# A change to a kernel

A Trainium2 kernel in Tile. Each change is traced through the code before it is run; then its result is given, and at the end why.

## The inputs

From the reference program:

~~~python
kernel_name = 'mk_gnn_resnorm_d1_gnn_r8_608c05'
~~~

The reference program's inputs, by name, type and shape:

~~~text
x: float32 [6250, 256]
src: int32 [200000]
dst: int32 [200000]
L0_gnn_W_gc: float32 [256, 256]
L0_gnn_b_gc: float32 [256]
L0_gnn_W_res: float32 [256, 256]
L0_gnn_b_res: float32 [256]
L0_gnn_Wg: float32 [256, 64]
L0_gnn_bg: float32 [64]
L0_gnn_w1: float32 [64, 256, 512]
L0_gnn_b1: float32 [64, 512]
L0_gnn_w2: float32 [64, 512, 256]
L0_gnn_b2: float32 [64, 256]
L0_gnn_gamma: float32 [256]
L0_gnn_beta: float32 [256]
~~~

## The kernel

This version passes the check below. Parts that the changes do not touch are left out, as marked.

~~~python
from contextlib import ExitStack
import concourse.bass as bass
import concourse.tile as tile
from concourse import mybir
from concourse.bass import ds
from concourse.masks import make_identity
from concourse._compat import with_exitstack
F32 = mybir.dt.float32
F32R = mybir.dt.float32r
BF16 = mybir.dt.bfloat16
FP16 = mybir.dt.float16
I32 = mybir.dt.int32
U16 = mybir.dt.uint16
# ... lines 14 to 20 left out
PSUM = bass.MemoryType.PSUM
DRAM = bass.MemoryType.DRAM
DVE_E = mybir.EngineType.DVE
# ... lines 24 to 26 left out
N = 6250
TP = 125
NT = N // TP
D = 256
# ... lines 31 to 36 left out
NGR = 1568
NGU = -(-NE // 128)
WIN = 128
WIDE = WIN + 4
ACW = N + WIN
# ... lines 42 to 44 left out
UNIT = 0.25
UNIT_CODE, CLASS_CODE = 13 << 2, 8 << 2
NU = -(-NT // 3)
# ... lines 48 to 53 left out
HAVE = [max(r for r, s in SIZES if s > 128 * k) for k in range(1, MOST)]
ENDS = [r + sum(min(r, h) for h in HAVE) for r in HAVE]
COLS = E + sum(HAVE)
FULL = CAP // 128
# ... lines 58 to 64 stand in the diff
SYNCED = mybir.DependencyInfo(mybir.DependencyClass.Sync, mybir.DependencyReason.DATA)
def _node(g):
    return N * min(1.0, g * 128 / NE) ** 2
def _plan():
# ... lines 69 to 74 left out
    def fits(g, k, w, n):
        return span(g + (n - 1) * k, k) <= w and spread(g, (n - 1) * k) + 1.0 + w <= WIDE and span(g, n * k) <= WIN
    def cost(k, w, n):
        te = (13.8 + n * k * (0.027 + 0.0071 * w)) / 0.83
        ve = (4.0 + n * (0.19 + k * (0.105 + 0.0089 * w))) / 0.8
        return max(te, ve, (8.5 + n * 0.35) / 0.83)
    dense, g, us = [], 0, 10.0
    while us < (NGU - g) * 1.45:
# ... lines 83 to 108 left out
DENSE, GATHER = _plan()
GD = GATHER[0][0]
ND = len(DENSE)
WMAX = max(c[2] for c in DENSE)
NPM = -(-max(c[3] for c in DENSE) // 8) * 8
NC = ND + len(GATHER)
PAIRS = 8
# ... lines 116 to 125 left out
def gnn_moe_kernel(ctx, tc, x_in, x_turned, src, dst, bases, nexts, firsts, parts, lasts, runs, W_gc, b_gc, W_res, b_res, Wg, bg, w1, b1, w2, b2,
                   gamma, beta, out):
    nc = tc.nc
    V, S, G, T = nc.vector, nc.scalar, nc.gpsimd, nc.tensor
    def floor_div(o, v, by):
        V.tensor_scalar(o, v, 1.0 / by, 0.5 / by - 0.5, op0=ALU.mult, op1=ALU.add)
        V.tensor_scalar(o, o, MAGIC, MAGIC, op0=ALU.add, op1=ALU.subtract)
# ... lines 133 to 142 left out
    def f32(ap):
        return ap.bitcast(F32)
# ... lines 145 to 151 left out
    const = ctx.enter_context(tc.tile_pool(name="const", bufs=1))
    ident = const.tile([128, 128], F32, name="ident")
    make_identity(nc, ident)
    iota_f = const.tile([128, 128], F32, name="iota_f")
    G.iota(iota_f, pattern=[[1, 128]], base=0, channel_multiplier=0,
           allow_small_or_imprecise_dtypes=True)
# ... lines 158 to 162 left out
    pidx = const.tile([128, 1], F32, name="pidx")
    G.iota(pidx, pattern=[[0, 1]], base=0, channel_multiplier=1,
           allow_small_or_imprecise_dtypes=True)
# ... lines 166 to 179 left out
    w_gc = picked.bitcast(F32)[:, :2 * D].rearrange("p (k d) -> p k d", k=2)
    with tc.tile_pool(name="edges", bufs=1) as ep, \
            tc.tile_pool(name="ps_s", bufs=1, space=PSUM) as ps_s, \
            tc.tile_pool(name="ps_g", bufs=1, space=PSUM) as ps_g, ExitStack() as later:
# ... lines 184 to 186 left out
        place_in = ep.tile([128, NQ * PAIRS], U16, name="place_in")
        floor_in = ep.tile([128, TP, 2], U16, name="floor_in")
        keyg = ep.tile([128, NGR - GD], FP16, name="keyg")
        okc = ep.tile([128, ND], F32, name="okc")
        places = ep.tile([ND, NPM], I32, name="places")
        base_i = ep.tile([1, NC], I32, name="base_i")
        step_i = ep.tile([1, ND], I32, name="step_i")
        shift = ep.tile([128, NC + 1], F32, name="shift")
        okd = ep.tile([128, 1], F32, name="okd")
        s_out = ep.tile([TP, NT], F32, name="s_out")
        some = ep.tile([1, 1], I32, name="some")
        redo = ep.tile([1, 1], I32, name="redo")
        wipe = ep.tile([1, 1], I32, name="wipe")
        redo_f = ep.tile([1, 1], F32, name="redo_f")
        some_f = ep.tile([1, 1], F32, name="some_f")
        def pairs(t, c0, n, m):
            return t[:, c0:c0 + n].rearrange("p (c r) -> p c r", r=2)[:, :, None, :] \
                .to_broadcast([128, n // 2, m, 2])
        def hot_pairs(o, t, c0, n, m):
            V.tensor_tensor(o, pairs(t, c0, n, m),
# ... lines 207 to 213 stand in the diff
            return pair_of[t // 2][:, t % 2, :]
        banks = [ps_s.tile([128, 512], F32, name=f"sm{i}") for i in range(2)]
        spare_bank = ps_g.tile([128, 512], F32, name="spare", tag="pg")
        def projected(t0, bank, w):
            to = bank[:TP, :].rearrange("p (u d) -> p u d", u=2)
            for u in range(2):
                for k in range(2):
                    T.matmul(to[:, u, :], quad_of[(t0 + u) // 4][:, (t0 + u) % 4, k, :], w[:, k, :], start=(k == 0), stop=(k == 1))
            return to
        manual = later.enter_context(ExitStack())
        manual.enter_context(tc.manual_schedule())
        nmis = ep.tile([128, 3], F32, name="nmis")
        held_by = nmis[:, 2:3]
        off_place = ep.tile([1, 1], F32, name="off_place")
        with tc.tile_pool(name="late", bufs=1) as lp, tc.tile_pool(name="both", bufs=2) as bp, \
                tc.tile_pool(name="deg", bufs=1) as dp, tc.tile_pool(name="hot", bufs=2) as hp, \
                tc.tile_pool(name="ps_deg", bufs=1, space=PSUM) as ps_deg, \
                tc.tile_pool(name="ps_a", bufs=2, space=PSUM) as ps_a:
# ... lines 232 to 240 left out
            srcf = dp.tile([128, NGR], F32, name="srcf")
            CG, NOW = 56, 64
            HEAD = 3 * CG
# ... lines 244 to 250 left out
            part = dp.tile([128, 2, ND], F32, name="part")
            G.dma_start(out=part, in_=parts.rearrange("p (k c) -> p k c", k=2))
# ... lines 253 to 255 left out
            G.dma_start(out=following[:, :GD], in_=nexts.to_broadcast([128, GD]))
            w_res = dp.tile([128, 2, D], F32, name="w_res")
            def x_quad(q):
                n = min(4, NT - 4 * q)
# ... lines 260 to 269 stand in the diff
            rows_w = dp.tile([128, 2, ND], F32, name="rows_w")
            a, wides = 0, []
            for c, (g0, k, w, n) in enumerate(DENSE):
                if c == ND - 1 or DENSE[c + 1][2] != w:
                    G.memset(wide[:, DENSE[a][0]:g0 + k * n], float(w - 1))
                    wides.append((DENSE[a][0], g0 + k * n, w))
                    S.activation(rows_w[:, 0, a:c + 1], ones[:, a:c + 1], AF.Copy, scale=float(w - 1))
                    a = c + 1
            S.activation(rows_w[:, 1, :], rows_w[:, 0, :], AF.Copy, scale=-1.0, bias=float(WIDE - 1))
# ... lines 279 to 282 left out
            G.tensor_scalar(held_by, pidx, float(NE % 128), float(NE // 128 - GD), op0=ALU.is_lt, op1=ALU.add)
            G.memset(zeros, 0.0)
            if GD % PAIRS:
# ... lines 286 to 331 left out
            run = dp.tile([128, NC], F32, name="run")
# ... lines 333 to 357 left out
            def off_windows():
                V.tensor_scalar(away[:, 1, :], okc, float(WIDE - 1), None, op0=ALU.is_gt)
                V.tensor_tensor(away[:, 3, :], first[:, 1:ND + 1], first[:, :ND], ALU.subtract)
                V.tensor_scalar(away[:, 3, :], away[:, 3, :], float(WIN - 1), None, op0=ALU.is_gt)
                V.tensor_tensor(away[:, 2, :], run[:, :ND], first[:, :ND], ALU.is_gt)
            def off_limits():
                V.tensor_tensor(limits[:, 0, :], limits[:, 0, :], run[0:1, :], ALU.is_gt)
                V.tensor_tensor(limits[:, 1, :], limits[:, 1, :], run[0:1, :], ALU.is_lt)
                V.tensor_reduce(off_place, limits.rearrange("p k c -> p (k c)"), AX.X, ALU.max)
            def placed():
# ... lines 368 to 370 left out
                pp = ps_a.tile([ND, 128], F32, name="pp", tag="pt")
                T.transpose(pp, clip, ident)
                V.tensor_tensor_scan(risen, ones[:ND, :NPM], pp[:, :NPM], 0.0, op0=ALU.mult, op1=ALU.max)
                V.tensor_copy(places, risen)
            degp = ps_deg.tile([128, LEVELS, 2], F32, name="degp")
            V.memset(degp, 0.0)
            def residual(t0):
                pr = projected(t0, ps_a.tile([128, 512], F32, name="pr"), w_res)
# ... lines 379 to 384 stand in the diff
                8: lambda: V.tensor_tensor(kd, dstf[:, :GD], base, ALU.subtract),
                10: lambda: V.scalar_tensor_tensor(kc, kd, 0.0, upmost, op0=ALU.max, op1=ALU.min),
                12: lambda: V.tensor_tensor(unfit, kc, kd, ALU.not_equal),
                16: lambda: S.activation(kd, unfit, AF.Copy, accum_out=nmis[:, 0:1]),
                17: lambda: S.activation(mf[:, :GD], unfit, AF.Copy, scale=-4.0 * FAR, bias=4.0 * FAR),
                18: lambda: V.tensor_scalar(past, keyg, 0.0, None, op0=ALU.is_ge),
                20: lambda: V.scalar_tensor_tensor(fit, keyg, float(WIN), past, op0=ALU.is_lt, op1=ALU.mult),
                21: lambda: S.activation(past, fit, AF.Copy, accum_out=nmis[:, 1:2]),
                22: lambda: S.activation(mf[:, GD:], fit, AF.Copy, scale=FAR),
                24: lambda: G.dma_start(out=mis_dram, in_=mf),
# ... lines 395 to 400 stand in the diff
                V.tensor_tensor(hot_row, pairs(code, c0, CG, LEVELS),
                                floors[:, None, :, :].to_broadcast([128, CG // 2, LEVELS, 2]), ALU.max)
                hot_col = hp.tile([128, CG // 2, NT, 2], BF16, name="hot_col")
                V.tensor_tensor(hot_col, pairs(hi_b, c0, CG, NT),
                                tiles_2[:, None, :, :].to_broadcast([128, CG // 2, NT, 2]), ALU.is_equal)
                bytes_of = hot_row.bitcast(FP8).rearrange("p c m (r b) -> p c m r b", r=2)
                if i == 2:
                    split(HEAD, NGR)
                    G.tensor_tensor(following[:, :GD], following[:, :GD], base, ALU.subtract)
                    V.scalar_tensor_tensor(upmost, following[:, :GD], 0.0, wide, op0=ALU.add, op1=ALU.min)
                    past_1 = kd_all.bitcast(BF16)
                    V.tensor_scalar(past_1, hi_b[:, :NQ * PAIRS], 2.0 * NU, None, op0=ALU.is_ge)
                    V.scalar_tensor_tensor(third, hi_b[:, :NQ * PAIRS], 4.0 * NU, past_1, op0=ALU.is_ge, op1=ALU.add, saturate=False)
                    class_in = upper.bitcast(BF16)[:, :NQ * PAIRS]
                    V.tensor_scalar(class_in, third, float(CLASS_CODE), float((1 << 8) + UNIT_CODE), op0=ALU.mult, op1=ALU.add)
                    V.scalar_tensor_tensor(place_in, lo_t[:, :NQ * PAIRS], 256.0, class_in, op0=ALU.mult, op1=ALU.add)
                    V.scalar_tensor_tensor(past_1, third, -2.0 * NU, hi_b[:, :NQ * PAIRS], op0=ALU.mult, op1=ALU.add)
                    for g, h, w in wides:
                        S.activation(wide[:, g:h], past_1[:, g:h], AF.Copy, scale=0.5 * w)
# ... lines 420 to 425 left out
                    nc.sync.dma_start(out=bgate, in_=bcast_rows(bg, TP))
                if i == 8:
                    G.tensor_tensor(bsum, bsum, bres, ALU.add)
                if i in masks:
# ... lines 430 to 441 stand in the diff
                    nc.scalar.dma_start(out=z_dram[6272:ACW, :], in_=zeros[:ACW - 6272, :])
                if i % 3 == 2 and 5 <= i <= 23:
                    r = (i - 2) // 3 * 7
                    nc.scalar.dma_start(out=z_dram[0:6272, :].rearrange("(p r) d -> p r d", p=128)[:, r - 7:r, :],
# ... lines 446 to 449 left out
                if i == 7:
                    S.activation(keyg[:, NGU - GD:], dstf[:, NGU:], AF.Copy)
                if i == NGR // CG - 1:
# ... lines 453 to 457 left out
            V.tensor_tensor(rise[:, 1:, :], dsb[:, 1:, :], dsb[:, :LEVELS - 1, :], ALU.subtract)
            V.tensor_mul(rise[:, 1:, :], rise[:, 1:, :], steps[:, :LEVELS - 1, :])
            level = dsb[:, 1:, 1]
            V.tensor_tensor(level, rise[:, 1:, 1], rise[:, :LEVELS - 1, 1], ALU.subtract)
# ... lines 462 to 468 stand in the diff
            V.tensor_scalar_max(s_out, pd, 1.0)
            S.activation(s_out, s_out, AF.Sqrt)
            off_windows()
            V.reciprocal(s_out, s_out)
# ... lines 473 to 476 left out
            V.tensor_scalar(okc, okc, pidx, None, op0=ALU.is_ge)
            pdm = ps_a.tile([128, 128], F32, name="pdm", tag="pt")
            T.transpose(pdm, bad.to_broadcast([128, 128]), ident)
            V.tensor_reduce(okd, pdm, AX.X, ALU.max)
            V.tensor_scalar(okd, okd, 0.0, None, op0=ALU.is_equal)
            V.tensor_scalar(okc, okc, okd, None, op0=ALU.mult)
            V.tensor_tensor(key[:, NOW:GD], kc[:, NOW:], wide[:, NOW:], ALU.add)
        V.tensor_scalar(below_b, iota_f[:TP, :TP], pidx[:TP], None, op0=ALU.is_gt, saturate=False)
        V.tensor_copy(ident_1[:, :TP], ident[:TP, :TP], saturate=False)
        V.tensor_scalar(ident_1[:, TP:], pidx[:TP], 0.0, None, op0=ALU.is_ge, saturate=False)
        def one_of(o, eb, n):
            V.tensor_tensor(o, eb[:, :, :, None].to_broadcast([TP, n, 2, E]),
                            iota_f[:TP, None, None, :E].to_broadcast([TP, n, 2, E]), ALU.is_equal)
        def ranked(o, tmp, pick, rk, n):
            first = V.tensor_tensor(tmp, pick, rk[:, :, None, :].to_broadcast([TP, n, 2, E]), ALU.mult).ins
            with nc.allow_low_precision(reason="whole numbers up to 124"):
# ... lines 493 to 497 left out
        with tc.tile_pool(name="xs", bufs=1) as xs, tc.tile_pool(name="hotg", bufs=2) as hg, \
                tc.tile_pool(name="res", bufs=1) as rsp, tc.tile_pool(name="rows", bufs=1) as rp, \
                tc.tile_pool(name="hotc", bufs=3) as hc, tc.tile_pool(name="cnt", bufs=1) as cp, \
# ... lines 501 to 508 stand in the diff
            NR = 8
            ring = []
            for i in range(NR):
                r = rp.tile([128, 2 * D + 2], F32R, name=f"r{i}")
# ... lines 513 to 518 stand in the diff
            def add_rows(pg, r, hot, first, last):
                T.matmul(pg, hot, r[:, D:], start=first, stop=False)
                T.matmul(pg[:, :D], hot, r[:, :D], start=False, stop=last)
            def rows_of(col, name):
                to = rsp.tile([WIN, WIN], F32, name=name)
                V.tensor_scalar(to, iota_f, shift[:, col:col + 1], None, op0=ALU.is_equal)
                return to
            def sums_done(res, c):
                row = nc.values_load(base_i[0:1, c:c + 1], engines=(SP_E,), min_val=0, max_val=N,
                                     skip_runtime_bounds_check_because="at most N")
                nc.sync.dma_start(out=z_dram[ds(row, WIN), :], in_=res)
            ends_met = {}
            live = {"carry": []}
# ... lines 532 to 550 stand in the diff
                if p not in held_rows:
                    return
                rows = held_rows.pop(p)
                bank = ps_c.tile([128, 512], F32, name="pc")[:TP].rearrange("p (u d) -> p u d", u=2)
# ... lines 555 to 562 stand in the diff
            def zero_rows(r):
                rows = y_dram[0:128 * YR, :].rearrange("(p r) d -> p r d", p=128)[:, r:r + 1, :] if r < YR else \
                    y_dram[128 * YR:2 * N, :].rearrange("(p r) d -> p r d", r=1)
                nc.sync.dma_start(out=rows, in_=h_dram[N:N + 1, :D].to_broadcast([rows.shape[0], D])
                                  .rearrange("p (r d) -> p r d", r=1))
            def left_edges():
# ... lines 569 to 571 left out
                pn = banks[1][0:1, :128]
                T.transpose(pn, nmis[:, 0:1], ident)
                spare = xs.tile([TP, 2], F32, name="s_in")
                nm, again = spare[0:1, 0:1], spare[0:1, 1:2]
                V.tensor_reduce(nm, pn, AX.X, ALU.max)
                V.tensor_scalar(again, nm, 1.0, off_place, op0=ALU.add, op1=ALU.max)
                V.tensor_scalar(redo_f, again, 1.0, None, op0=ALU.min)
                V.tensor_scalar(nm, nm, 1.0, float(NGU), op0=ALU.add, op1=ALU.mult)
# ... lines 580 to 589 stand in the diff
            def lo_of(q):
                if q < NQ:
                    lo = lo_bufs[q % 3]
                    V.tensor_tensor(lo[:, :, :TP, :], pairs(place_in, q * PAIRS, PAIRS, TP),
                                    floor_in[:, None, :, :].to_broadcast([128, PAIRS // 2, TP, 2]), ALU.max)
                    los[q] = lo.bitcast(WIDE8).rearrange("p c m (r b) -> p c m r b", r=2)
            def hot_of(q):
                if q < NQ:
                    m = NU * max(DENSE[groups[g][0]][2] for g in range(q * PAIRS, min(q * PAIRS + PAIRS, GD)))
                    hots[q] = hc.tile([128, PAIRS // 2, m, 2], BF16, name="hotk", padded_shape=[128, PAIRS // 2, NU * WMAX, 2])
                    hot_pairs(hots[q], key, q * PAIRS, PAIRS, m)
            making = {1: lo_of, 5: hot_of}
            def put_in(to, pc):
                return S.activation(to, pc, AF.Copy, scale=1.0 / UNIT)
            def apart(c, i, t0, t1):
                b, u = t0 // NU, t0 % NU
                each = words[c % 2].bitcast(U8).rearrange("p u (w f) -> p u w f", f=4)
                S.activation(counts[:, t0:t1, :], each[:TP, u:u + t1 - t0, :WIN, b], AF.Copy,
                             accum_out=read_sums[:, 6 * c + i:6 * c + i + 1])
# ... lines 609 to 618 stand in the diff
                    if j % 8 == 0:
# ... lines 620 to 626 stand in the diff
                    if c == 0 and j == 0:
                        live["puts"].append(put_in(words[0][:, :, :w], pc).ins)
                    else:
                        if j == 0:
                            step = nc.values_load(step_i[0:1, c:c + 1], engines=(DVE_E,), min_val=0, max_val=WIN - 1,
                                                  skip_runtime_bounds_check_because="clipped to the window")
                            put = put_in(words[c % 2][:, :, 1:w], pc[:, :, 1:])
                            to, had = words[c % 2][:, :, 0:1], words[(c - 1) % 2][:, :, ds(step, 1)]
                        else:
                            put = put_in(words[c % 2][:, :, 1:][:, :, ds(at, w - 1)], pc[:, :, 1:])
                            to = had = words[c % 2][:, :, ds(at, 1)]
                        for a in live["adds"]:
                            tc.declare_no_dep(put.ins, a, reason="other columns of the window")
                        live["carry"].append((to, pc[:, :, 0:1], had, j))
                        live["puts"].append(put.ins)
                if r in making:
                    making[r](g // PAIRS + 2)
                if i == k - 1 and j == n - 1:
                    carried(0)
            def carried(but):
                while len(live["carry"]) > but:
                    to, more, had, j = live["carry"].pop(0)
                    add = V.scalar_tensor_tensor(to, more, 1.0 / UNIT, had, op0=ALU.mult, op1=ALU.add).ins
                    tc.add_manual_dep(add, live["puts"][j].name, SYNCED, reason="its bank, and the column of the part in front")
                    for a in live["puts"][j + 1:]:
                        tc.declare_no_dep(add, a, reason="columns behind it")
                    live["adds"].append(add)
            def multiply(c, t):
                sm, ok = banks[c % 2], okc[:, c:c + 1]
                T.matmul(sm, counts[:, t, :], hrow(t), start=(t == 0), stop=(t == NT - 1))
                if t % 12 == 7 and 0 <= 4 * (c - 1) + t // 12 <= YR:
                    zero_rows(4 * (c - 1) + t // 12)
                if t == 1:
                    nc.sync.dma_start(out=row_sums.bitcast(I32), in_=words[c % 2][TP:TP + 1, :, :WIN])
                if t == 24:
                    V.tensor_copy(row_sums, row_sums.bitcast(I32))
                if t == 30:
                    live["resd"] = rsp.tile([WIN, D + 2], F32, name="resd")
                    by = banks[(c + 1) % 2][:, 2 * D - 2:]
                    T.matmul(by, row_sums, two, start=True, stop=True)
                    S.activation(live["resd"][:, D:], by, AF.Copy, scale=ok)
                    S.copy(all_sums[:, c:c + 1], by[:, 0:1])
                if (c, t) == (ND - 1, 36):
                    read_right()
                if t == 3 and c:
                    taken(c - 1)
                if (c, t) == (ND - 1, NT - 1):
                    taken(c)
            def read_right():
# ... lines 676 to 678 left out
                bank = banks[ND % 2]
# ... lines 680 to 708 left out
            def x_make(z, xr, n, rows_x):
# ... lines 710 to 716 left out
                def scaled(u):
# ... lines 718 to 752 left out
            def x_rank(bank, n, toi, ranks, counted, picks):
# ... lines 754 to 765 left out
                def summed():
                    live["ranked"] = ranked(ranks, tmp, pick, bank[:TP, :n * E].rearrange("p (t e) -> p t e", t=n), n)
                def copied():
                    c = S.copy(counted, turned[:, :, TP]).ins
                    tc.add_manual_dep(c, live["ranked"].name, SYNCED, reason="one bank, one engine at a time")
                    S.copy(picks, turned[:, :, :TP], saturate=False)
# ... lines 772 to 782 left out
                    return
                live["x"] = (t0, *x_load(node_rows(z_dram, t0, 2), node_rows(r_dram, t0, 2), 2))
            def x_step(c, t):
                bank = banks[(c + 1) % 2]
# ... lines 787 to 793 stand in the diff
                if u in makes and live.get("steps"):
                    live["steps"].pop(0)()
                if u == turn:
                    now = live.pop("x", None)
                    if now:
                        live["xT"] = (now[0], x_turn(bank, now[2], 2))
                    if c and (c, t) != (ND - 1, 30):
                        x_next(c)
                if u == logits and "xT" in live:
                    x_logits(bank, live["xT"][1], 2)
                if u == tops[0] and "xT" in live:
                    t0 = live.pop("xT")[0]
                    live["steps"] = x_top(bank, 2, top[:, t0:t0 + 2, :], topi[:, t0:t0 + 2, :])
                    live["at_x"] = t0
                if u in tops and live.get("steps"):
                    live["steps"].pop(0)()
                if u == ranks[0] and "at_x" in live:
                    t0 = live.pop("at_x")
                    live["steps"] = x_rank(bank, 2, topi[:, t0:t0 + 2, :], rank_in[:, :, t0:t0 + 2],
                                           count_in[:, t0:t0 + 2], pick_t[:, t0:t0 + 2, :])
                for _ in range(ranks.count(u)):
                    if live.get("steps"):
                        live["steps"].pop(0)()
            def begin_rows():
                first_rows()
            def dense():
                made_of = 1
                cuts = [0, 9, NU, NU + 9, 2 * NU, 2 * NU + 8, NT]
# ... lines 822 to 831 left out
                g, n = 0, DENSE[0][1] * DENSE[0][3]
                for g in range(n):
                    yield 0.3, lambda g=g: count(g)
                    if g % 2 and made_of < NT:
                        yield 1.4, lambda t=made_of: both(t)
                        made_of += 2
                for p in range(6):
                    yield 0.0, lambda p=p: apart(0, p, cuts[p], cuts[p + 1])
# ... lines 840 to 853 stand in the diff
                                yield 0.0, lambda d=d, p=p: apart(d, p, cuts[p], cuts[p + 1])
                        if c == 0 and made_of <= NT + 1:
                            yield 1.4, lambda t=made_of: both(t)
                            made_of += 2
                            if made_of > NT + 1:
# ... lines 859 to 867 stand in the diff
            lead = sum(us for us, _ in work[:before_rows]) + LEAD
            every = (sum(us for us, _ in work) - lead - 5.0) / len(rows)
            batch = {}
            def hot_rows(n):
                if n >= len(rows):
                    return
                i, g = rows[n]
                m = min(HB, GATHER[i][0] + GATHER[i][1] - g)
                hot = hg.tile([128, HB, WIN], F32R, name="hot")
                V.tensor_tensor(hot[:, :m, :], keyg[:, g - GD:g - GD + m, None].to_broadcast([128, m, WIN]),
                                iota_f[:, None, :].to_broadcast([128, m, WIN]), ALU.is_equal)
                for u in range(m):
                    batch[n + u] = (hot[:, u, :], n + m if u == 0 else None)
            def gather(n):
                i, g = rows[n]
                g0, k = GATHER[i]
                if g == g0:
                    live["pg"] = ps_g.tile([WIN, D + 2], F32, name="pg", padded_shape=[WIN, 512])
                hot, further = batch.pop(n)
# ... lines 887 to 919 left out
            n_redo = nc.values_load(redo, min_val=0, max_val=1,
                                    skip_runtime_bounds_check_because="a flag")
            ge = later.enter_context(tc.tile_pool(name="gen", bufs=1))
            again = later.enter_context(tc.For_i(0, n_redo, 1))
            n_wipe = nc.values_load(wipe, min_val=0, max_val=1,
                                     skip_runtime_bounds_check_because="a flag")
            with tc.For_i(0, n_wipe, 1):
                for a, b in ((0, 6272), (6272, ACW)):
                    p = 128 if a == 0 else b - a
                    rows = z_dram[a:b, :].rearrange("(p r) d -> p r d", p=p)
                    nc.sync.dma_start(out=rows, in_=h_dram[N:N + 1, None, :D + 2].to_broadcast([p, (b - a) // p, D + 2]))
            n_groups = nc.values_load(some, min_val=0, max_val=NGU,
                                      skip_runtime_bounds_check_because="all groups or none")
            with tc.For_i(0, n_groups, 1) as gi:
# ... lines 934 to 962 left out
                n_win = nc.values_load(numi, min_val=0, max_val=N // WIN + 1,
                                       skip_runtime_bounds_check_because="counted from the node numbers")
                with tc.For_i(0, n_win, 1):
                    at = ge.tile([128, 1], F32, name="at")
# ... lines 967 to 971 left out
                    hot = hg.tile([128, WIN], F32R, name="hot_e", tag="hot", padded_shape=[128, HB * WIN])
# ... lines 973 to 978 left out
            with tc.For_i(0, NT, 1) as ti:
# ... lines 980 to 985 left out
                most = ge.tile([TP, 1, 2], F32, name="most")
# ... lines 987 to 1031 left out
    before = rt.tile([128, NT + 1], F32, name="before")
# ... lines 1033 to 1038 left out
    G.iota(dump, pattern=[[128, COLS]], base=2 * N + 1, channel_multiplier=1,
           allow_small_or_imprecise_dtypes=True)
# ... lines 1041 to 1070 left out
        S.activation(q_p, q, AF.Copy, scale=digit[:, j:j + 1])
# ... lines 1072 to 1100 left out
        V.scalar_tensor_tensor(idp, idf, 0.0, dump, op0=ALU.is_equal, op1=ALU.mult)
# ... lines 1102 to 1125 left out
    def bases(o, before, n, name):
        hi = rt.tile([128, n], F32, name=name + "_hi")
        floor_div(hi, before, 128)
        lo = rt.tile([128, n], F32, name=name + "_lo")
# ... lines 1130 to 1136 left out
    def slots(o, n, ranks):
# ... lines 1138 to 1142 left out
        carry = past[:, :, o:o + n]
        V.tensor_scalar(carry, s, 128.0, None, op0=ALU.is_ge)
# ... lines 1145 to 1218 left out
        V.max(out=best[:, t, :], in_=logit[:, t, :])
        V.max_index(out=besti[:, t, :], in_max=best[:, t, :], in_values=logit[:, t, :])
# ... lines 1221 to 1224 left out
    both = rt.tile([TP, NB, E], BF16, name="both")
# ... lines 1226 to 1253 left out
    V.scalar_tensor_tensor(scr, own_p, own, lower, op0=ALU.is_equal, op1=ALU.mult, accum_out=place)
# ... lines 1255 to 1257 left out
        V.scalar_tensor_tensor(first_b, place, float(h), first_b if k else place, op0=ALU.min, op1=ALU.add)
    first_m = rt.tile([128, 2], BF16, name="first_m")
    V.tensor_scalar(first_m, part_of, first_b, None, op0=ALU.mult)
# ... lines 1261 to 1266 left out
    T.matmul(order_p, number, at_place, start=True, stop=True)
# ... lines 1268 to 1274 left out
        V.scalar_tensor_tensor(lack, past, float(c), lack if k else blk, op0=ALU.is_ge, op1=ALU.add)
    col = rt.tile([TP, 2, NT], F32, name="col")
    V.scalar_tensor_tensor(col, past, 1.0, blk, op0=ALU.add, op1=ALU.add)
    V.scalar_tensor_tensor(col, lack, float(MOST), col, op0=ALU.is_lt, op1=ALU.mult)
# ... lines 1279 to 1290 left out
    def layer_weights(at, engines=(SP_E,)):
        er = nc.values_load(at, engines=engines, min_val=0, max_val=E - 1,
                            skip_runtime_bounds_check_because="an expert")
# ... lines 1294 to 1296 left out
    def layer_bias(at, er=None):
        if er is None:
            er = nc.values_load(at, engines=(DVE_E,), min_val=0, max_val=E - 1,
                                skip_runtime_bounds_check_because="an expert")
# ... lines 1301 to 1306 left out
    def second_weights(at):
        er = nc.values_load(at, engines=(SP_E,), min_val=0, max_val=E - 1,
                            skip_runtime_bounds_check_because="an expert")
# ... lines 1310 to 1343 left out
    V.tensor_scalar(g1, g2, 1.0, None, op0=ALU.add)
# ... lines 1345 to 1370 left out
    with tc.tile_pool(name="ex", bufs=2) as xp, \
            tc.tile_pool(name="ps_t", bufs=1, space=PSUM) as ps_t, \
            tc.tile_pool(name="ps_h", bufs=4, space=PSUM) as ps_h, \
            tc.tile_pool(name="ps_y", bufs=2, space=PSUM) as ps_y:
        written = []
        def free_of_last(w):
            written.append(w)
            if len(written) > AHEAD:
                for u in written[-AHEAD:-1]:
                    tc.declare_no_dep(w, u, reason="different rows of y_dram")
                tc.add_manual_dep(w, written[-AHEAD - 1].name, SYNCED, reason="the fourth write before")
# ... lines 1382 to 1432 left out
            py = ps_y.tile([128, D], F32, name="py")
# ... lines 1434 to 1442 left out
                py = ps_y.tile([128, D], F32, name="py")
# ... lines 1444 to 1454 left out
        def columns(tab, e):
# ... lines 1456 to 1459 left out
        def slotted():
            rows = [rows_in(columns(ids, e), slots_of_turn[e]) for e in range(EARLY)]
            xgTs = [turned_in(rows[0], slots_of_turn[0])]
            for e in range(-1, E):
# ... lines 1464 to 1472 left out
                if e >= 0:
                    alone = turns[e] not in beside and turns[e] not in beside.values()
                    to = columns(dest, e)
# ... lines 1476 to 1482 left out
                if e % 4 == 0 and e < NT:
                    xs = x[:, e:min(e + 4, NT), :]
# ... lines 1485 to 1504 left out
        with tc.manual_schedule(engines={PE_E, ACT_E, DVE_E, SP_E}):
# ... lines 1506 to 1508 left out
        n_left = nc.values_load(nleft, min_val=0, max_val=1,
                                skip_runtime_bounds_check_because="a flag")
        with tc.For_i(0, n_left, 1), tc.tile_pool(name="all", bufs=1) as ap:
            with tc.For_i(0, E, 1) as r:
# ... lines 1513 to 1524 left out
                with tc.For_i(0, FULL, 1) as i:
                    idc = xp.tile([128, 1], I32, name="idc")
                    V.tensor_copy(idc, ids8[:, ds(i, 1)])
                    to = xp.tile([128, 1], I32, name="toc")
# ... lines 1529 to 1531 left out
    with tc.tile_pool(name="fin", bufs=1) as fp, tc.tile_pool(name="gat", bufs=7) as gp, \
            tc.tile_pool(name="fl", bufs=2) as fl, \
            tc.tile_pool(name="ps_m", bufs=1, space=PSUM) as ps_m, \
            tc.tile_pool(name="ps_f", bufs=6, space=PSUM) as ps_f, tc.manual_schedule():
# ... lines 1536 to 1568 left out
        scale = fp.tile([TP, D], F32, name="scale")
        V.scalar_tensor_tensor(scale, pv, 1.0 / N, msq, op0=ALU.mult, op1=ALU.subtract)
        V.tensor_scalar(scale, scale, 0.0, BN_EPS, op0=ALU.max, op1=ALU.add)
# ... lines 1572 to 1578 left out
        part = {}
# ... lines 1580 to 1584 left out
        def scaled(t0, n):
            xs = x[:, t0:t0 + n, :]
# ... lines 1587 to 1606 left out
        def rows_out(t0, n):
# ... lines 1608 to 1611 left out
            here = n - n * 2 // 5 if t0 < NT - 4 else n // 2
# ... lines 1613 to 1628 left out
def kernel(**inputs):
# ... lines 1630 to 1636 left out
    def put(name, a):
        arrays[f"in_{name}_dram"] = a
        args.append(nc.dram_tensor(f"in_{name}_dram", a.shape, _mybir.dt.from_np(a.dtype), kind="ExternalInput").ap())
# ... lines 1640 to 1676 left out
~~~

## The check

Each version is built for the chip and then run in the instruction-level simulator with its race detector on. The run must end, and the outputs must be finite and agree with the reference within bounds. A version can fail by a data race, a semaphore race, a deadlock, NaN or inf, wrong values, a read of memory that it has not written, or a refusal by the build. The simulator fills memory that was never written with NaN and refuses most reads of bytes that still belong to an earlier tile. Tile gives a tile its slot at its first write; tiles of one tag take their slots in the order in which the code first writes them, while other ready work may be reordered; a deadlock over slots is found when the kernel is built.

## Change 1, to the kernel above

~~~diff
--- before.py
+++ after.py
@@ -58,7 +58,7 @@
 STEP = 16384.0
 AHEAD = 4
 EARLY = 4
-OPENING, SECOND = 48, 80
+OPENING, SECOND = 48, 112
 LEVELS = 64
 def _place(r):
     return r + sum(min(r, h) for h in HAVE), 1 + sum(r < h for h in HAVE), next(s for a, s in SIZES if r < a)
@@ -207,7 +207,14 @@
                             iota_2[:, None, :m, :].to_broadcast([128, n // 2, m, 2]), ALU.is_equal)
         QUADS = -(-NT // 4)
         KEPT = NT // 2 - QUADS
-        pair_of = {p: ep.tile([TP, 2, 2 * D], F32R, name=f"h{p}", tag=f"h{p}") for p in range(KEPT)}
+        EARLY_P = KEPT
+        early_p = [ep.tile([TP, 2, 2, D], F32, name=f"p{j}", tag=f"h{j}") for j in range(EARLY_P // 2)]
+        pair_of = {}
+        def new_pair(p):
+            to = p + EARLY_P // 2 if p < KEPT - EARLY_P // 2 else p - KEPT + EARLY_P // 2 if p < KEPT else p
+            pair_of[p] = ep.tile([TP, 2, 2 * D], F32R, name=f"h{p}", tag=f"h{to}")
+        for p in range(KEPT - EARLY_P // 2):
+            new_pair(p)
         quad_of = [ep.tile([128, 4, 2, TP], F32, name=f"x{q}", tag=f"h{KEPT + q}", padded_shape=[128, 4, 2, 128])
                    for q in range(QUADS)]
         def hrow(t):
@@ -260,10 +267,11 @@
                 nc.sync.dma_start(out=quad_of[q][:, :n], in_=x_turned[:, 8 * q * TP:(8 * q + 2 * n) * TP]
                                   .rearrange("p (t k n) -> p t k n", t=n, k=2))
             x_quad(0)
+            nc.sync.dma_start(out=w_gc, in_=W_gc.rearrange("(k p) d -> p k d", p=128))
+            x_quad(1)
             nc.sync.dma_start(out=w_res, in_=W_res.rearrange("(k p) d -> p k d", p=128))
-            for q in range(1, QUADS):
+            for q in range(2, QUADS):
                 x_quad(q)
-            nc.sync.dma_start(out=w_gc, in_=W_gc.rearrange("(k p) d -> p k d", p=128))
             wide = dp.tile([128, GD], FP16, name="wide")
             upmost = dp.tile([128, GD], FP16, name="upmost")
             past = upmost[:, :NGR - GD]
@@ -379,6 +387,10 @@
                 rx = bp.tile([TP, 2, D], F32, name="rx")
                 S.copy(rx, pr)
                 node_dma(nc.sync, False, rx, node_rows(r_dram, t0, 2))
+            def ahead_of_degrees(p):
+                pr = projected(2 * p, ps_a.tile([128, 512], F32, name="pr"), w_gc)
+                S.copy(early_p[p // 2][:, p % 2], pr)
+            jobs = {-1: range(0, 1), 0: range(1, 4), 2: range(4, EARLY_P - 1), NGR // CG - 2: range(EARLY_P - 1, EARLY_P)}
             dstf = lp.tile([128, NGR], F32, name="dstf", tag="dst")
             mf = lp.tile([128, NGR], F32, name="mf", tag="b")
             masks = {
@@ -395,6 +407,8 @@
             }
             off = [(S.activation, (keyg[:, g0 - GD:g0 - GD + k], dstf[:, g0:g0 + k], AF.Identity),
                     neg[:, ND + c:ND + c + 1]) for c, (g0, k) in enumerate(GATHER)]
+            for p in jobs[-1]:
+                ahead_of_degrees(p)
             for i in range(NGR // CG):
                 c0 = i * CG
                 hot_row = hp.tile([128, CG // 2, LEVELS, 2], U16, name="hot_row")
@@ -430,12 +444,18 @@
                     masks[i]()
                 if i == 10:
                     placed()
+                if i == 2:
+                    for p in jobs[2]:
+                        ahead_of_degrees(p)
                 for c in range(CG):
                     r = c % 2
                     T.matmul(degp[64 * r:64 * r + NT], hot_col[:, c // 2, :, r],
                              bytes_of[:, c // 2, :, r, :], start=(c0 + c < 2), stop=(c0 + c >= NGR - 2))
                 if 0 < i <= NT // 2:
                     residual(2 * i - 2)
+                if i != 2:
+                    for p in jobs.get(i, ()):
+                        ahead_of_degrees(p)
                 if i == 5:
                     for k in range(2):
                         nc.scalar.dma_start(out=h_dram[N:N + 1, k * D:(k + 1) * D], in_=zeros[0:1, :D])
@@ -462,7 +482,6 @@
             degs = dp.tile([128, LEVELS - 1, 2], F32, name="degs")
             V.tensor_tensor(degs[:, :, 0], level, rise[:, 1:, 0], ALU.add)
             V.tensor_tensor(degs[:, :, 1], level, rise[:, 1:, 0], ALU.subtract)
-            firsts_p = [projected(0, banks[1], w_gc), projected(2, spare_bank, w_gc)]
             pd = ps_a.tile([TP, NT], F32, name="pd", tag="pt")
             T.matmul(pd, degs.rearrange("p l b -> p (l b)")[:, :TP], fold, start=True, stop=True)
             off_parts()
@@ -501,8 +520,22 @@
                 tc.tile_pool(name="ps_c", bufs=5, space=PSUM) as ps_c:
             words = [cp.tile([128, NU, WIDE], I32, name=f"words{i}") for i in range(2)]
             counts = cp.tile([TP, NT, WIN], F32R, name="counts")
-            for i, a, b, clear in ((0, 0, 9, V), (0, 9, NU, G), (1, 0, NU, G)):
-                clear.memset(words[i][:, a:b, :], 0)
+            lo_bufs = [hc.tile([128, PAIRS // 2, 128, 2], U16, name=f"lo{i}", bufs=1) for i in range(3)]
+            for lo in lo_bufs:
+                G.memset(lo[:, :, TP:, :], 0)
+                G.memset(lo[:, :, TP:TP + 1, :], UNIT_CODE)
+            after = xs.tile([TP, 2, D + 2], F32, name="z")[:, 0, :TP]
+            G.tensor_scalar(after, iota_f[:TP, :TP], -1.0, pidx[:TP], op0=ALU.add, op1=ALU.is_equal)
+            HB = 4
+            back = hg.tile([128, HB, WIN], F32R, name="hot")[:TP, 0, :TP]
+            G.tensor_tensor(back, ident[:TP, :TP], after, ALU.subtract)
+            for p in range(1, EARLY_P, 2):
+                for u in range(2):
+                    one = early_p[p // 2][:, 1, u, :]
+                    G.tensor_scalar(one, one, s_out[:, 2 * p + u:2 * p + u + 1], None, op0=ALU.mult)
+                if p == 1:
+                    for clear, a, b in ((V, 0, 9), (G, 9, NU)):
+                        clear.memset(words[0][:, a:b, :], 0)
             read_sums = cp.tile([TP, 6 * ND], F32, name="read_sums")
             all_sums = cp.tile([WIN, ND], F32, name="all_sums")
             unread = ep.tile([128, 1], F32, name="unread")
@@ -513,6 +546,7 @@
                 G.memset(f32(r[:, 2 * D:2 * D + 1]), 1.0)
                 G.memset(f32(r[:, 2 * D + 1:]), 0.0)
                 ring.append(r)
+            G.memset(words[1], 0)
             def fetch(r, idx):
                 G.indirect_dma_start(out=f32(r[:, :2 * D]), out_offset=None, in_=h_dram[:, :],
                                      in_offset=bass.IndirectOffsetOnAxis(ap=idx, axis=0))
@@ -532,19 +566,22 @@
             stages = [counts.rearrange("p t w -> p (t w)")[:, i * 2 * D:(i + 1) * 2 * D] for i in range(NT * WIN // (2 * D))]
             stages += [r[:TP, :2 * D] for r in ring]
             held_rows = {}
-            HB = 4
-            after = xs.tile([TP, 2, D + 2], F32, name="z")[:, 0, :TP]
-            G.tensor_scalar(after, iota_f[:TP, :TP], -1.0, pidx[:TP], op0=ALU.add, op1=ALU.is_equal)
-            back = hg.tile([128, HB, WIN], F32R, name="hot")[:TP, 0, :TP]
-            G.tensor_tensor(back, ident[:TP, :TP], after, ALU.subtract)
             def halves(t):
-                ps = firsts_p[t // 2] if t < 4 else projected(t - 1, (banks[1], spare_bank)[t // 2 % 2], w_gc)
+                p = t // 2
+                ps = early_p[p // 2][:, p % 2] if p < EARLY_P else projected(t - 1, (banks[1], spare_bank)[p % 2], w_gc)
+                scaled = p < EARLY_P and p % 2
                 rows = held_rows[t // 2] = [stages[(u - NT) % len(stages)] for u in (t - 1, t)]
                 for u in range(2):
-                    S.activation(rows[u][:, :D], ps[:, u, :], AF.Copy, scale=s_out[:, t - 1 + u:t + u])
+                    if scaled:
+                        S.copy(rows[u][:, :D], ps[:, u, :])
+                    else:
+                        S.activation(rows[u][:, :D], ps[:, u, :], AF.Copy, scale=s_out[:, t - 1 + u:t + u])
                 for u in range(2):
-                    V.scalar_tensor_tensor(rows[u][:, D:], ps[:, u, :], s_out[:, t - 1 + u:t + u], f32(rows[u][:, :D]),
-                                           op0=ALU.mult, op1=ALU.subtract)
+                    if scaled:
+                        G.tensor_tensor(rows[u][:, D:], ps[:, u, :], f32(rows[u][:, :D]), ALU.subtract)
+                    else:
+                        V.scalar_tensor_tensor(rows[u][:, D:], ps[:, u, :], s_out[:, t - 1 + u:t + u],
+                                               f32(rows[u][:, :D]), op0=ALU.mult, op1=ALU.subtract)
                 for u in range(2):
                     node_dma(nc.sync, False, f32(rows[u]), h_dram[(t - 1 + u) * TP:(t + u) * TP, :])
             def steps_of(p):
@@ -555,8 +592,8 @@
                 for u in range(2):
                     for k in range(2):
                         T.matmul(bank[:, u, :], back, rows[u][:, k * D:(k + 1) * D], start=(k == 0), stop=(k == 1))
-                if p >= KEPT:
-                    pair_of[p] = ep.tile([TP, 2, 2 * D], F32R, name=f"h{p}", tag=f"h{p}")
+                if p not in pair_of:
+                    new_pair(p)
                 S.copy(pair_of[p][:, :, :D], bank)
                 V.tensor_tensor(pair_of[p][:, :, D:], bank, f32(pair_of[p][:, :, :D]), ALU.subtract)
             YR = 2 * N // 128
@@ -580,10 +617,6 @@
                 V.tensor_scalar(some_f, nm, float(NGU), None, op0=ALU.min)
             groups = [(c, j, i) for c, (g0, k, w, n) in enumerate(DENSE) for j in range(n) for i in range(k)]
             hots, los = {}, {}
-            lo_bufs = [hc.tile([128, PAIRS // 2, 128, 2], U16, name=f"lo{i}", bufs=1) for i in range(3)]
-            for lo in lo_bufs:
-                G.memset(lo[:, :, TP:, :], 0)
-                G.memset(lo[:, :, TP:TP + 1, :], UNIT_CODE)
             row_sums = cp.tile([NU, WIN], F32R, name="row_sums")
             two = cp.tile([NU, 2], F32R, name="two")
             G.memset(f32(two), 1.0)
@@ -609,10 +642,13 @@
             def count(g):
                 c, j, i = groups[g]
                 g0, k, w, n = DENSE[c]
+                r = g % PAIRS
                 if i == 0:
-                    live["pc"] = ps_c.tile([128, 512], F32, name="pc")
-                r = g % PAIRS
-                pc = live["pc"][:, :NU * w]
+                    here = j % min(3, 512 // (NU * w))
+                    if here == 0:
+                        live["bank"] = ps_c.tile([128, 512], F32, name="pc")
+                    live["pc"] = live["bank"][:, here * NU * w:(here + 1) * NU * w]
+                pc = live["pc"]
                 T.matmul(pc, los[g // PAIRS][:, r // 2, :, r % 2, 0], hots[g // PAIRS][:, r // 2, :NU * w, r % 2],
                          start=(i == 0), stop=(i == k - 1))
                 if i == k - 1:
@@ -620,7 +656,7 @@
                         _, live["at"] = nc.values_load_multi_w_load_instructions(
                             places[c:c + 1, j:j + 8], engines=(ACT_E, DVE_E), min_val=0, max_val=WIDE - w,
                             skip_runtime_bounds_check_because="clipped to what the window leaves")
-                    carried(1)
+                    carried(4)
                     at, pc = live["at"][j % 8], pc.rearrange("p (u w) -> p u w", w=w)
                     if j == 0:
                         live["adds"], live["carry"], live["puts"] = [], [], []
@@ -787,7 +823,7 @@
                 twice = c >= ND - 2
                 u = (t - 4) % 20 if twice else t - 4
                 makes, turn, logits, tops, ranks = ((0, 2, 4, 5), 6, 9, (10, 11, 12, 13), (14, 14, 15, 17, 19)) if twice else \
-                    ((0, 2, 4, 6), 9, 19, (22, 24, 26, 27), (28, 29, 32, 36, 39))
+                    ((0, 2, 4, 6), 11, 20, (23, 25, 26, 27), (28, 29, 32, 36, 39))
                 if u == 0 and "x" in live:
                     t0, z, xr = live["x"]
                     live["steps"] = x_make(z, xr, 2, node_rows(x_dram, t0, 2))
@@ -840,14 +876,24 @@
                 todo = {}
                 for c in range(1, ND):
                     g0, k, w, n = DENSE[c]
-                    us = max(0.03 + 0.0071 * w, (n * (0.19 + k * (0.105 + 0.0089 * w)) / 0.85 - 9.0) / (n * k))
                     for j in range(n):
                         at = 1 + j * 34 // n if c == 1 else NT * (c - 2) + 35 + j * NT // n
-                        todo.setdefault(at, []).extend((us, g) for g in range(g0 + j * k, g0 + j * k + k))
+                        for g in range(g0 + j * k, g0 + j * k + k):
+                            if g % PAIRS == 0 or g == g0:
+                                run = todo.setdefault(at, [])
+                            run.append(g)
+                def spent(c):
+                    if c >= ND:
+                        return 13.0, 5.0
+                    g0, k, w, n = DENSE[c]
+                    return 13.9 + n * k * (0.02 + 0.0071 * w), 5.0 + n * (0.19 + k * (0.105 + 0.0089 * w))
+                def step_us(c):
+                    te, ve = (0.7 * a + 0.3 * b for a, b in zip(spent(c + 1), spent(c + 2)))
+                    return max(te / 0.83, ve / 0.78) / NT
                 for c in range(ND):
                     for t in range(NT):
-                        for us, g in todo.get(NT * c + t, []):
-                            yield us, lambda g=g: count(g)
+                        for g in todo.get(NT * c + t, []):
+                            yield 0.0, lambda g=g: count(g)
                         for at, p in ((41, 0), (43, 1), (46, 2), (48, 3), (51, 4), (54, 5)):
                             d = c + 1 if at < NT else c
                             if t == at % NT and 0 < d < ND:
@@ -859,9 +905,9 @@
                                 yield 0.0, begin_rows
                         if c == 0 and t == 45:
                             yield 0.0, lambda: left_edges()
-                        yield 0.22, lambda c=c, t=t: multiply(c, t)
+                        yield step_us(c), lambda c=c, t=t: multiply(c, t)
                         if 4 <= t < 44:
-                            yield 0.04, lambda c=c, t=t: x_step(c, t)
+                            yield 0.0, lambda c=c, t=t: x_step(c, t)
             work = list(dense())
             rows = [(i, g) for i, (g0, k) in reversed(list(enumerate(GATHER))) for g in range(g0, g0 + k)]
             before_rows = next(i for i, (_, run) in enumerate(work) if run is begin_rows)
~~~

### Trace

1. The hunks, in order.
- `SECOND` 48/80 → 48/112; its use is left out.
- `KEPT = 25 - 13 = 12`, `EARLY_P = 12`. Six new F32 tiles `early_p[0..5]` take tags h0..h5 (pool `ep`, bufs=1). `new_pair` maps pairs to tags.
- The `w_gc` load moves ahead of `x_quad(1)`.
- New `ahead_of_degrees(p)`: a projection into `ps_a` tag `pr`, then an ACT copy into `early_p`. `jobs` schedules p.
- The jobs are called before and inside the degree loop.
- `firsts_p` is removed.
- `lo_bufs`, `after`, `back` move up. GpSimd scales the odd pairs of `early_p` in place. The `words[0]` memsets move and the `words[1]` memset comes later.
- `halves` reads `early_p` for p < 12, with a GpSimd subtract into F32R `rows` for odd p.
- `steps_of` allocates pairs lazily.
- `count` packs up to 3 parts j into one `ps_c` bank, and `carried(1)` becomes `carried(4)`.
- The `x_step` positions and the pacing of `dense` change.

2. Jobs. `NGR // CG = 28`. The keys give -1:{0}, 0:{1,2,3}, 2:{4..10}, 26:{11}, so all 12 pairs are written once.
- Pair p reads tiles 2p and 2p+1 ≤ 23, quads 0..5, all loaded by `x_quad` before the loop.
- `w_gc` is loaded earlier in code than its first reader.
- Tag `pr` has two slots. Each use is four matmuls and one `S.copy`, shared with `residual` in code order, so each slot frees at the next ACT copy.
- In `projected`, u=1's `start` clears the bank's bits after u=0's group has ended. Data stay.

3. Tags. Pairs 0..5 go to h6..h11, which are free. Pairs 6..11 go to h0..h5, after `early_p[0..5]`. Pairs ≥ 12 go to h12.., the quads' tags, as before.
- Does pair 6 wait for a slot whose release comes later? `early_p[j]` is last read in `halves` for pair 2j+1. Pair 6+j is written in `steps_of(6+j)`, which needs `held_rows[6+j]` from `halves` of pair 6+j.
- 2j+1 ≤ 6+j for j ≤ 5. At j=5 both are pair 11, and `halves` precedes `steps_of` because `if p not in held_rows: return`.
- `made_of` rises by 2, so pairs come in rising order and no cycle forms.
- Size: `early_p` holds 2·2·256·4 = 4096 B, the same as a pair's 2·512·4. SBUF does not grow.

4. GpSimd scaling. `one = early_p[p//2][:, 1, u, :]` and the scalar `s_out[:, 2p+u]` are both SBUF with 125 partitions, which is legal for that engine.
- `s_out` is finished by `V.reciprocal(s_out, s_out)` earlier in code.
- In `halves(t)`, t = 2p+1, the column `t-1+u` equals 2p+u, the same index. `scaled` holds exactly for odd p < 12, so each pair is scaled once.
- `G.tensor_tensor(rows[u][:, D:], ps, f32(rows…), subtract)` reads `early_p` in SBUF whenever `scaled`, never PSUM. GpSimd writing an F32R output has a precedent in `back`, but that alone does not prove legality. The Trainium skill does not say.

5. Moved set-up. `after` takes tag `z` in `xs`, and `back` takes tag `hot` in `hg` (bufs=2). Both were already first users of their tags, and only memsets were passed over. `words[0]` is cleared over 0:9 and 9:17 at p == 1, and `words[1]` whole. Both come before any `count`.

6. Packing in `count`. NU = 17, per-bank count m = min(3, 512 // (17w)): w ≤ 10 gives 3, w 11..15 gives 2, w 16..30 gives 1. The widths come from `_plan`, which is left out. The author's `min(3, …)` has an effect only if some w ≤ 15.
- Columns: (here+1)·17·w ≤ 512, in bounds.
- j=0 gives here=0, so every chunk opens a new bank.
- Bits: `todo` keeps g in rising order, so group j ends before j+1's `start` clears the bank's bits. Finished data stay and are read by ACT and DVE only, so the values hold.

7. Slots of `ps_c` (5 bufs) with `carried(4)`. At the end of part j, `carried(4)` runs before the append, so at most 4 old entries plus j remain.
- With m=1, take j=4: entries 0..3 are held, none is popped, and 4 is appended. Five banks are held.
- At j=5, i=0, the code allocates a sixth tile, whose first matmul needs bank 0 released. Bank 0's last reader is `add` for j=0, emitted on DVE at the end of j=5.
- That add depends on `puts[0]`, not on the j=5 matmul, so only queue order on DVE could close a cycle. Under `manual_schedule`, a DVE instruction emitted between the allocation and the add, and waiting on later PE work, would close it. `hot_of` and `lo_of` sit there when k > 1. `hot_of` waits for a `hotk` slot (bufs=3) and `lo_of` for its `lo` buffer, which matmuls of batch q-1 free; where those matmuls are earlier than the stuck matmul, they close nothing.
- `steps_of` also allocates tag `pc` and its `V.tensor_tensor` reads that bank. If it falls while 5 banks are held, its matmul waits for an add queued behind its own DVE reader, which is a cycle. This needs n ≥ 5 with m=1 in chunks 0 or 1. With m=3, five entries span at most 3 banks. The values of n and w are left out.

8. Bank sharing between engines. Before the change each part had its own bank, and `tc.add_manual_dep(add, puts[j], reason="its bank, …")` kept ACT's `put` and DVE's `add` apart on it. Now parts j, j+1, j+2 share a bank.
- `add` for j reads `pc[:, :, 0:1]` on DVE. `put` for j+1 and j+2 reads the same bank on ACT, on all 128 partitions.
- The line `for a in live["puts"][j + 1:]: tc.declare_no_dep(add, a, reason="columns behind it")` removes the edge between add j and those later puts. It was written for the SBUF columns of `words`, but it names the instruction pair.
- The manual edge reaches only `puts[j]`. Run m=3 by hand. At the end of j=5, add 0 is emitted. It reads bank A (parts 0,1,2), waits on put 0, and is declared free of puts 1..4. Puts 1 and 2 read bank A.
- Does another edge order put 2 before add 0? The `places` load feeds only registers at j % 8 == 0. `hot_of` waits on PE reads, not on ACT. A DVE instruction in between might wait on a later ACT instruction during `both(t)`, but that is not so at every j.
- At a chunk's end, `carried(0)` emits the adds for n-5..n-1 right after put n-1. Add n-2 waits on put n-2 only, while put n-1 reads the same bank whenever (n-1) % m ≠ 0. The earlier adds wait on still earlier puts. `tc.declare_no_dep(put.ins, a)` drops the reverse direction too.
- The Trainium skill, "PSUM — Partial Sum Buffer", states that ScalarE and VectorE on one bank × quadrant collide, reads against reads and disjoint columns included. Nothing printed orders this pair.

9. Pacing. `run = todo.setdefault(at, [])` is set at g == g0 first, so it is always bound, and whole batches of 8 keep their order. In `x_step`, the positions 11, 20, 23..27, 28..39 stay ascending and below 40, so the order make, turn, logits, top, rank is kept. Four `tops` slots remain.

10. Weighing. The tags, the early projections and the accumulation bits close on printed lines. The slot cycle of step 7 is only possible and depends on unseen widths. It would show at build. The fault of step 8 arises for any chunk with m ≥ 2 and n ≥ 2, which the packing was written for: the ACT `put` and the DVE `add` meet on a shared bank with their edge declared away. The forecast is a PSUM bank conflict reported by the race detector.

Verdict before the run: it fails with a data race (chance of passing: 40 in 100).

### Result

The version failed with a data race.

~~~text
PsumBankConflict: PSUM bank conflict (core 0): DVE READ(pc_3310) and the earlier Activation READ(pc_3310) both use PSUM bank 7, partitions 0-31, and nothing orders them: the earlier instruction is Activation instruction #207 and engine DVE is only synchronized with Activation instructions through #205.
Prior Instruction I-3368 : ACT Activation wait:S[PE_49]>=2043 out=[dt.int32@words1_2485_set:R[Activation_tmp_26917][[2244, 128], [132, 17], [1, 5]]] in=[dt.float32@pc_3310_set+205:[[512, 128], [6, 17], [1, 5]], 0, 4, 0] func=ActivationFunctionType.Copy  update:S[Activation_49]++1
Current Instruction I-3388 : DVE TensorScalarPtr wait:S[DVE_49]>=252 out=[dt.int32@words1_2485_set:R[DVE_tmp_26947][[2244, 128], [132, 17]]] in=[dt.float32@pc_3310_set:[[512, 128], [6, 17]], 4, dt.int32@words1_2485_set:R[DVE_tmp_26947][[2244, 128], [132, 17]]] op0=AluOpType.mult reverse0=False op1=AluOpType.add reverse1=False apply_transpose=False is_tensor_scalar_addr=False is_scalar_tensor_tensor=True is_tensor_tensor_scan=False negate_second_output=False  update:S[DVE_49]++1
~~~

## Trying a fix

Step 8 found this. With w=6 a part fills 102 columns, so I-3368, at +205, is the `put` of the third part in pc_3310, and I-3388, at +0, the first part's `add`. DVE knows ACT only through #205; the put is #207.

~~~diff
--- before.py
+++ after.py
@@ -674,5 +674,7 @@
                         for a in live["adds"]:
                             tc.declare_no_dep(put.ins, a, reason="other columns of the window")
-                        live["carry"].append((to, pc[:, :, 0:1], had, j))
+                        m = min(3, 512 // (NU * w))
+                        last = min(j - j % m + m, n) - 1
+                        live["carry"].append((to, pc[:, :, 0:1], had, last))
                         live["puts"].append(put.ins)
                 if r in making:
@@ -682,8 +684,8 @@
             def carried(but):
                 while len(live["carry"]) > but:
-                    to, more, had, j = live["carry"].pop(0)
+                    to, more, had, last = live["carry"].pop(0)
                     add = V.scalar_tensor_tensor(to, more, 1.0 / UNIT, had, op0=ALU.mult, op1=ALU.add).ins
-                    tc.add_manual_dep(add, live["puts"][j].name, SYNCED, reason="its bank, and the column of the part in front")
-                    for a in live["puts"][j + 1:]:
+                    tc.add_manual_dep(add, live["puts"][last].name, SYNCED, reason="the last part in its bank, and the column of the part in front")
+                    for a in live["puts"][last + 1:]:
                         tc.declare_no_dep(add, a, reason="columns behind it")
                     live["adds"].append(add)
~~~

Each `add` now waits for the last `put` on its bank. That put is already emitted: `carried(4)` pops part j-5, whose bank ends by part j-3, and `carried(0)` runs after the chunk's last put. ACT's order covers the puts between, and no PSUM is added. The put it waits for is emitted before the next part opens a bank, so no slot cycle should follow. The earlier run stopped at this conflict, so a later fault in the moved work may still show. Chance of passing: 76 in 100.

The patched version passed the check.

The pass bears out the cause, and the patch cures the fault: each `add` waits for the last `put` on its bank, which is no more order than the shared bank needs. The packing and `carried(4)` stay. No second place needed mending in the printed lines. The patched version was not run on a chip.

## Why change 1 failed

The rule comes from the message and the Trainium skill, "PSUM — Partial Sum Buffer": ScalarE and VectorE may not touch one bank × quadrant at once, reads and disjoint columns included. Before the change each part had its own `pc` tile, so `puts[j]` was the bank's only ACT reader.

On a chip an overlap raises `PSUM_COLLISION` and corrupts the reads. Whether this pair overlaps there is not run.

The trace in hindsight. Step 8 decided it, by the real cause.

- Step 10, "any chunk with m ≥ 2 and n ≥ 2": chunk 0 with n = 2 has only add 1, which waits on the last put.
- Step 8, `tc.declare_no_dep(put.ins, a)` "drops the reverse direction too": that direction does not arise on a shared bank. The adds emitted before put j belong to parts up to j-5, and a bank holds at most three parts, so each put on a bank is emitted before that bank's adds. This line needed no mending.

Steps 6, 7 and 10 rested on left-out widths, and the message gives w = 6 for the chunk that failed. The slot cycle of step 7 did not arise, since the version built; the patched version keeps `carried(4)` and builds too. The F32R write from GpSimd in step 4 remains in the patched version and passes the build and the simulator.

To carry over. When a change packs several results into one PSUM bank, recheck each `add_manual_dep` and `declare_no_dep` between ACT and DVE accesses to that bank, reads included. Each such pair on a shared quadrant must be ordered, in one direction or the other, even where the columns differ. Here the adds are emitted after the bank's puts, so each add waits on the last of them.
